# A change to a kernel

A Trainium2 kernel in raw Bass. Each change is traced through the code before it is run; then its result is given, and at the end why.

## The inputs

From the reference program:

~~~python
kernel_name = 'mk_gnn_ffn_d1_gnn_r8_cc42c7'
~~~

The reference program's inputs, by name, type and shape:

~~~text
x: float32 [6250, 256]
src: int32 [100000]
dst: int32 [100000]
L0_gnn_Wsrc: float32 [256, 256]
L0_gnn_bsrc: float32 [256]
L0_gnn_Wdst: float32 [256, 256]
L0_gnn_bdst: float32 [256]
L0_gnn_Wval: float32 [256, 256]
L0_gnn_bval: float32 [256]
L0_gnn_attn: float32 [1, 8, 32]
L0_ffn_gate_w: float32 [256, 16]
L0_ffn_gate_b: float32 [16]
L0_ffn_w1: float32 [16, 256, 512]
L0_ffn_b1: float32 [16, 512]
L0_ffn_w2: float32 [16, 512, 256]
L0_ffn_b2: float32 [16, 256]
L0_ffn_gamma: float32 [256]
L0_ffn_beta: float32 [256]
~~~

## The kernel

This version passes the check below. Parts that the changes do not touch are left out, as marked.

~~~python
from contextlib import ExitStack
import concourse.bass as bass
from concourse import mybir
F32 = mybir.dt.float32
BF16 = mybir.dt.bfloat16
I32 = mybir.dt.int32
U32 = mybir.dt.uint32
ALU = mybir.AluOpType
ACT = mybir.ActivationFunctionType
AX = mybir.AxisListType
P = 128
BIG = 1e38
EPS = 1e-5
def build_gnn_moe(nc, x, src, dst, Wsrc, bsrc, Wdst, bdst, Wval, bval, attn,
                  gate_w, gate_b, w1, b1, w2, b2, gamma, beta, out):
    N, D = x.shape
    E = src.shape[0]
    H = attn.shape[1]
    FH = D // H
    NE, _, F = w1.shape
    KB = D // P
    FB = F // P
    NT = -(-N // P)
    LAST = N - (NT - 1) * P
    J = 4
    R = 4
    COLS = -(-E // (P * R * J)) * R * J
    GROUPS = COLS // J
    REC = D + 2 * H
    ACC = D + H
    M1 = J + 1
    TB = 7
    NBATCH = NT // TB
    S2 = 2 * NT
    WR = 3
    GR = 3
    MT = 2 * (-(-(2 * NT * P + NE * (P - 1)) // (2 * P)))
    assert NT == TB * NBATCH and (NT - 3) % 2 == 0 and GROUPS % R == 0 and D == 256 and F == 512
    with ExitStack() as ctx:
        def sb(name, shape, dt=F32):
            return ctx.enter_context(nc.sbuf_tensor(name, shape, dt))
        def sem(name):
            return ctx.enter_context(nc.semaphore(name))
        def dram(name, shape, dt=F32):
            return nc.dram_tensor(name, shape, dt, kind="Internal").ap()
        sv_table = dram("sv_table", [NT * P, 2 * D])
        d_table = dram("d_table", [NT * P, D])
        records = dram("records", [COLS * P, REC])
        lane_tails = dram("lane_tails", [P + 1, REC])
        expert_in = dram("expert_in", [MT * P, D])
        expert_out = dram("expert_out", [MT * P, D])
        node_x = sb("node_x", [P, NT, D])
        node_h = sb("node_h", [P, NT, D])
        src_all = sb("src_all", [P, COLS + R * J], I32)
        dst_all = sb("dst_all", [P, COLS + R * J], I32)
        same = sb("same", [P, COLS + J])
        minus_low = sb("minus_low", [P, COLS])
        dst_high = sb("dst_high", [P, COLS], BF16)
        pick = sb("pick", [P, COLS + 2 * J])
        span_part = sb("span_part", [P, 1])
        few_nodes = sb("few_nodes", [P, 1], I32)
        idx_src = [sb(f"idx_src{b}", [P, J], I32) for b in range(R)]
        idx_dst = [sb(f"idx_dst{b}", [P, J], I32) for b in range(R)]
        arena = sb("arena", [P, 18200])
        def part(at, *shape):
            n = 1
            for d in shape:
                n *= d
            v = arena[:, at:at + n]
            return v if len(shape) == 1 else v.rearrange("p (a b) -> p a b", a=shape[0])
        sv = [part(b * J * 2 * D, J, 2 * D) for b in range(R)]
        fd = [part(8192 + b * J * D, J, D) for b in range(R)]
        pick_diag = [fd[b][:, 1:3, :].rearrange("p a (n c) -> p (a n) c", c=P) for b in range(R)]
        th = [part(12288, J * D), part(14368, J * D)]
        msg = part(13312, J, ACC)
        rec = [part(16024 + b * J * REC, J, REC) for b in range(2)]
        carry = sb("carry", [P, ACC])
        hot_low = [sb(f"hot_low{b}", [P, J, P], BF16) for b in range(2)]
        hot_high = [sb(f"hot_high{b}", [P, J, NT], BF16) for b in range(2)]
        seg_mask = sb("seg_mask", [P, H * M1 + 1])
        score = sb("score", [P, H, M1])
        fmax = sb("fmax", [P, H * M1])
        smax = sb("smax", [P, H, M1])
        diff = sb("diff", [P, H, M1])
        wgt = sb("wgt", [P, H, M1])
        ident = sb("ident", [P, P])
        iota_p = sb("iota_p", [P, 1])
        iota_f = sb("iota_f", [P, P])
# ... lines 89 to 110 left out
        ZC = MT * D // (GROUPS // R - 1)
        assert ZC * (GROUPS // R - 1) == MT * D and ZC % (2 * R) == 0 and ZC // 2 <= 8 * NT
        zeros = nflag[:, :, :].rearrange("p k t -> p (k t)")[:, 0:ZC // 2]
        psum = ctx.enter_context(nc.psum_tensor("psum", [P, 8 * 512], F32))
# ... lines 115 to 125 left out
        stage = [sv1f[:, 768 * b:768 * b + 768] for b in range(2)]
# ... lines 127 to 152 left out
        W = NE * S2
# ... lines 154 to 184 left out
        sizes = (2, 5, 7, 7, 7, 7, 7, 5, 2)
        assert sum(sizes) == NT and max(sizes) <= TB
        last_batches = [(sum(sizes[:c]), sum(sizes[:c + 1])) for c in range(len(sizes))]
        def gathered_by(c):
            return 16 * 2 * sum(sizes[c % GR:c + 1:GR])
# ... lines 190 to 209 left out
        stage_stored = [sem(f"stage_stored{b}") for b in range(2)]
# ... lines 211 to 279 left out
        gathered = [sem(f"gathered{b}") for b in range(R)]
# ... lines 281 to 291 left out
        span_parts = sem("span_parts")
# ... lines 293 to 299 left out
        hot_used = sem("hot_used")
        def node_tiles(eng, head, tail=None):
            first, steps = 7, 6
            for t in range(first):
                head(t, t % 2, t)
                if tail and t:
                    tail(t - 1, (t - 1) % 2, t - 1)
            assert (NT - first) % steps == 0
            with eng.Fori(0, (NT - first) // steps) as i:
                for k in range(first, first + steps):
                    head(i * steps + k, k % 2, k)
                    if tail:
                        tail(i * steps + (k - 1), (k - 1) % 2, k - 1)
            if tail:
                tail(NT - 1, (NT - 1) % 2, NT - 1)
        def first_pass():
            for c in range(NBATCH + 1):
                for part_of_norm, tiles in ((0, range(0, 2)), (1, range(2, 3)), (2, range(3, 5)), (3, range(5, 7))):
                    if c < NBATCH:
                        yield "norm", part_of_norm, c
                    if c:
                        for k in tiles:
                            yield "tile", None, (c - 1) * TB + k
        def expert_tiles(eng, step):
            first, steps, rest = 4, 6, 2
            def turns_of(i):
                return lambda n, off=0: ((i + off) % n, (i + off) // n)
            def turns_in(p, k):
                return lambda n, off=0: ((k + off) % n, p * (steps // n) + (k + off) // n)
# ... lines 329 to 334 left out
            for i in range(MT - rest, MT):
                step(i, turns_of(i), i, i == MT - 1)
        def edge_groups(eng, head, tail=None):
            for g in range(R):
                head(g, g, g)
                if tail and g:
                    tail(g - 1, g - 1, g - 1)
            with eng.Fori(1, GROUPS // R) as i:
                for b in range(R):
                    head(i * R + b, b, R + b)
                    if tail:
                        tail(i * R + (b - 1) if b else (i - 1) * R + (R - 1), (b - 1) % R, R + b - 1)
            if tail:
                tail(GROUPS - 1, R - 1, GROUPS - 1)
        def by_nodes_a_group(eng, loop):
            eng.wait_ge(span_known, 1)
            few = eng.value_load(few_nodes[0:1, 0:1], min_val=0, max_val=1)
            with eng.If(few == 1):
                loop(True)
            with eng.Else():
                loop(False)
        @block.sync
        def _(sp):
            def load_x(c):
                full = min(TB, (N - c * TB * P) // P)
                sp.dma_start(node_x[:, c * TB:c * TB + full, :],
                             x[c * TB * P:(c * TB + full) * P, :].rearrange("(t p) d -> p t d", p=P)).then_inc(x_loaded[c], 16)
                if full < TB:
                    sp.wait_ge(x_padded, 1)
                    sp.dma_start(node_x[0:LAST, NT - 1, :], x[(NT - 1) * P:N, :]).then_inc(x_loaded[c], 16)
# ... lines 365 to 374 left out
            for c in range(2, NBATCH):
                load_x(c)
            sp.wait_ge(prev_set, 1)
            sp.dma_start(prev_dst[1:P, :], dst[0:(P - 1) * COLS].rearrange("(p j) -> p j", j=COLS)[:, COLS - 1:COLS],
                         allow_slow_non_contiguous=True).then_inc(prev_loaded, 16)
            sp.wait_ge(edges_padded, 2)
            full = E // COLS
            for arr, t in ((src, src_all), (dst, dst_all)):
                for a, z in ((0, 112), (112, full)):
                    sp.dma_start(t[a:z, 0:COLS], arr[a * COLS:z * COLS].rearrange("(p j) -> p j", j=COLS)).then_inc(edges_loaded, 16)
                sp.dma_start(t[full:full + 1, 0:E - full * COLS],
                             arr[full * COLS:E].rearrange("(p j) -> p j", p=1)).then_inc(edges_loaded, 16)
            def store_tile(t, s, least):
                sp.wait_ge(stage_ready, t + 1)
                sp.dma_start(sv_table[bass.ds(t * P, P), :], stage[s][:, 0:2 * D]).then_inc(stage_stored[s], 16)
                sp.dma_start(d_table[bass.ds(t * P, P), :], stage[s][:, 2 * D:3 * D]).then_inc(stage_stored[s], 16)
            node_tiles(sp, store_tile)
            rv = records.rearrange("(p j) r -> p j r", p=P)
            zero_rows = expert_in.rearrange("(p r) d -> p (r d)", p=P)
            sp.wait_ge(zeros_made, 1)
            def store_group(g, b, least):
                sp.wait_ge(side_ready, g + 1)
                sp.wait_ge(rec_ready, g + 1)
                sp.dma_start(rv[:, bass.ds(g * J, J), :], rec[b % 2]).then_inc(rec_stored[b % 2], 16)
                if b == 0 and least >= R:
                    sp.dma_start(zero_rows[:, bass.ds((g - R) * (ZC // R), ZC)].rearrange("p (a z) -> p a z", a=2),
                                 zeros.unsqueeze(1).to_broadcast([P, 2, ZC // 2])).then_inc(zeros_stored, 16)
            edge_groups(sp, store_group)
            for b in range(2):
                sp.wait_ge(rec_stored[b], 16 * (GROUPS // 2))
            sp.wait_ge(tail_ready, 2)
            sp.dma_start(lane_tails[0:P, :], tail_sb).then_inc(tail_stored, 16)
# ... lines 407 to 415 left out
            def load_weights(i, w, least):
                e = sp.value_load(tile_expert[0:1, bass.ds(i, 1)], min_val=0, max_val=NE - 1)
                def load_them():
                    if least >= WR:
                        sp.wait_ge(hidden, i - WR + 1)
                    sp.dma_start(w1_sb[w].unsqueeze(1), w1[bass.ds(e, 1), :, :].rearrange("a (k p) f -> p a k f", p=P)).then_inc(w1_loaded[w], 16)
                    if least >= WR:
                        sp.wait_ge(expert_done, i - WR + 1)
                    sp.dma_start(w2_sb[w].unsqueeze(1), w2[bass.ds(e, 1), :, :].rearrange("a (k p) f -> p a k f", p=P)).then_inc(w2_loaded[w], 16)
                if least < WR:
                    load_them()
                else:
                    before = sp.value_load(tile_expert[0:1, bass.ds(i - WR, 1)], min_val=0, max_val=NE - 1)
                    with sp.If(e != before):
                        load_them()
# ... lines 431 to 439 left out
            def load_tok(i, b, again):
                if again:
                    sp.wait_ge(tok_turned, i - 1)
                sp.dma_start(tok[b], expert_in[bass.ds(i * P, P), :]).then_inc(tok_loaded[b], 16)
            load_tok(0, 0, False)
            def load_expert(i, turns, least, last):
                if not last:
                    load_tok(i + 1, turns(2, 1)[0], least >= 1)
                if least >= WR:
                    load_weights(i, turns(WR)[0], least)
            expert_tiles(sp, load_expert)
            for c, (a, z) in enumerate(last_batches):
                sp.wait_ge(out_ready, c + 1)
                full = min(z, N // P) - a
                sp.dma_start(out[a * P:(a + full) * P, :].rearrange("(t p) d -> p t d", p=P),
                             got[c % GR][0][:, 0:full, :]).then_inc(out_stored[c % GR], 16)
# ... lines 456 to 461 left out
        def _(pool):
            pool.memset(node_x[:, NT - 1, :], 0.0).then_inc(x_padded, 1)
            pool.memset(src_all[:, COLS - 352:], 0).then_inc(edges_padded, 1)
            pool.memset(dst_all[:, COLS - 352:], N).then_inc(edges_padded, 1)
            pool.memset(ident[:, :], 0.0).then_inc(consts_made, 1)
            pool.iota(iota_f[:, :], pattern=[[1, P]], base=0, channel_multiplier=0,
                      allow_small_or_imprecise_dtypes=True).then_inc(consts_made, 1)
# ... lines 469 to 475 left out
            pool.wait_ge(attn_masked, 1)
            pool.affine_select(out=attn_head[:, :, :], in_=attn_head[:, :, :], compare_op=ALU.is_ge, fill=0.0,
                               base=0, pattern=[[P, KB], [-FH, H]], channel_multiplier=1).then_inc(attn_masked, 1)
            pool.wait_ge(attn_masked, 2)
            pool.affine_select(out=attn_head[:, :, :], in_=attn_head[:, :, :], compare_op=ALU.is_ge, fill=0.0,
                               base=FH - 1, pattern=[[-P, KB], [FH, H]], channel_multiplier=-1).then_inc(attn_masked, 1)
            pool.memset(prev_dst[:, :], -1).then_inc(prev_set, 1)
            pool.wait_ge(consts_made, 7)
            pool.affine_select(out=upper[:, :], in_=upper[:, :], compare_op=ALU.is_ge, fill=0.0,
                               base=0, pattern=[[1, P]], channel_multiplier=-1).then_inc(consts_made, 1)
            pool.affine_select(out=head_of[:, :], in_=head_of[:, :], compare_op=ALU.is_ge, fill=0.0,
                               base=0, pattern=[[1, D]], channel_multiplier=-FH).then_inc(consts_made, 1)
            pool.wait_ge(consts_made, 9)
            pool.affine_select(out=head_of[:, :], in_=head_of[:, :], compare_op=ALU.is_ge, fill=0.0,
                               base=FH - 1, pattern=[[-1, D]], channel_multiplier=FH).then_inc(consts_made, 1)
            pool.affine_select(out=ident[:, :], in_=ident[:, :], compare_op=ALU.not_equal, fill=1.0,
                               base=0, pattern=[[-1, P]], channel_multiplier=1).then_inc(consts_made, 1)
            pool.wait_ge(stage_stored[0], 16 * 2 * ((NT + 1) // 2))
            pool.wait_ge(stage_stored[1], 16 * 2 * (NT // 2))
            def gather_edges(few):
                def gather_group(g, b, least):
                    pool.wait_ge(idx_ready, g + 1)
                    pool.sem_inc(gathers_issued, 1)
                    for j in range(J):
                        pool.indirect_dma_start(sv[b][:, j, :], None, sv_table,
                                                bass.IndirectOffsetOnAxis(idx_src[b][:, j:j + 1], 0)).then_inc(gathered[b], 16)
                    for j in (0, J - 1) if few else range(J):
                        pool.indirect_dma_start(fd[b][:, j, :], None, d_table,
                                                bass.IndirectOffsetOnAxis(idx_dst[b][:, j:j + 1], 0)).then_inc(gathered[b], 16)
                edge_groups(pool, gather_group)
            by_nodes_a_group(pool, gather_edges)
            pool.wait_ge(node_idx_ready, 2)
            for b in range(2):
                pool.wait_ge(rec_stored[b], 16 * (GROUPS // 2))
            pool.wait_ge(tail_stored, 32)
            for c in range(NBATCH):
                b = c % 2
                if c >= 2:
                    pool.wait_ge(node_used, c - 1)
                for k in range(TB):
                    t = c * TB + k
                    pool.indirect_dma_start(node_rec[b][:, k, :], None, records,
                                            bass.IndirectOffsetOnAxis(idx_last[:, t:t + 1], 0)).then_inc(node_gathered[b], 16)
                    pool.indirect_dma_start(node_car[b][:, k, :], None, lane_tails,
                                            bass.IndirectOffsetOnAxis(idx_tail[:, t:t + 1], 0)).then_inc(node_gathered[b], 16)
            pool.wait_ge(slot_ready, 1)
            pool.wait_ge(zeros_stored, 16 * (GROUPS // R - 1))
            for t in range(NT):
                for s in (t, NT + t):
                    pool.indirect_dma_start(expert_in, bass.IndirectOffsetOnAxis(slot[:, s:s + 1], 0),
                                            node_h[:, t, :], None).then_inc(tokens_sent[t // TB], 16)
            for b in range(2):
                pool.wait_ge(eout_stored[b], 16 * (MT // 2))
            for c, (a, z) in enumerate(last_batches):
# ... lines 530 to 532 left out
                for k in range(z - a):
                    for h in range(2):
                        s = h * NT + a + k
                        pool.indirect_dma_start(got[b][h][:, k, :], None, expert_out,
                                                bass.IndirectOffsetOnAxis(slot[:, s:s + 1], 0)).then_inc(out_gathered[b], 16)
        @block.tensor
        def _(pe):
            pe.wait_ge(consts_made, 11)
            pe.wait_ge(weights_loaded, 16 * 3)
            for m in range(3):
                for k in range(KB):
                    for o in range(2):
                        ins = pe.transpose(bank[2 * m + k][:, o * P:(o + 1) * P],
                                           w_raw[:, 2 * m + o, k * P:(k + 1) * P], ident[:, :])
                    ins.then_inc(w_turned, 1)
            pe.wait_ge(w_kept, 6)
            def turn_tile(t, s, least):
                if least >= 2:
                    pe.wait_ge(hT_ready, t - 1)
                pe.wait_ge(row_ready, t + 1)
                for k in range(KB):
                    ins = pe.transpose(bank[s][:, k * P:(k + 1) * P], h_row[s][:, k * P:(k + 1) * P], ident[:, :])
                ins.then_inc(h_turned, 1)
            def project_tile(t, s, least):
                pe.wait_ge(hT_ready, t + 1)
                if least >= 2:
                    pe.wait_ge(stage_ready, t - 1)
                for k in range(KB):
                    pe.matmul(bank[2 + 2 * s][:, :], hT[s][:, k, :], wT[:, k, 0:2 * D], start=(k == 0), stop=(k == KB - 1))
                for k in range(KB):
                    ins = pe.matmul(bank[3 + 2 * s][:, 0:D], hT[s][:, k, :], wT[:, k, 2 * D:3 * D],
                                    start=(k == 0), stop=(k == KB - 1))
                ins.then_inc(projected, 1)
            node_tiles(pe, turn_tile, project_tile)
            pe.wait_ge(span_parts, 1)
            pe.matmul(bank[7][:, 0:1], ones[:, :], span_part[:, :], start=True, stop=True).then_inc(span_summed, 1)
            def turn_group(g, b, few, least):
                q = b % 2
                if least >= 2:
                    pe.wait_ge(silu_ready, g - 1)
                if few:
                    pe.wait_ge(pick_ready, g + 1)
                rows = J + 2 if few else 2 * J
                pe.wait_ge(gathered[b], (g - b) * (16 * rows // R) + 16 * rows)
                for j in range(J):
                    for k in range(KB):
                        to = zT4[q][:, j, k, :]
                        pe.matmul(to, sv[b][:, j, k * P:(k + 1) * P], ident[:, :],
                                  is_transpose=True, start=True, stop=False)
                        if few and j in (1, 2):
                            pe.matmul(to, fd[b][:, 0, k * P:(k + 1) * P], pick_diag[b][:, 2 * j - 2, :],
                                      start=False, stop=False)
                            ins = pe.matmul(to, fd[b][:, J - 1, k * P:(k + 1) * P], pick_diag[b][:, 2 * j - 1, :],
                                            start=False, stop=True)
                        else:
                            ins = pe.matmul(to, fd[b][:, j, k * P:(k + 1) * P], ident[:, :],
                                            is_transpose=True, start=False, stop=True)
                ins.then_inc(z_ready, 1)
            def count_degrees(g, b, first):
                pe.wait_ge(hot_ready, g + 1)
                pe.wait_ge(low_ready, g + 1)
                for j in range(J):
                    ins = pe.matmul(degree_ps, hot_low[b % 2][:, j, :], hot_high[b % 2][:, j, :],
                                    start=(first and j == 0), stop=False, skip_group_check=True)
                ins.then_inc(hot_used, 1)
            def score_group(g, b, least):
                q = b % 2
                if least >= 2:
                    pe.wait_ge(score_read, g - 1)
                pe.wait_ge(silu_ready, g + 1)
                for j in range(J):
                    for k in range(KB):
                        ins = pe.matmul(score_ps[q][:, j * H:(j + 1) * H], th[q][:, (j * KB + k) * P:(j * KB + k + 1) * P],
                                        attn_head[:, k, :], start=(k == 0), stop=(k == KB - 1))
                ins.then_inc(scored, 1)
                if least >= 1:
                    count_degrees(g - 1, b - 1, least == 1)
            def score_edges(few):
                edge_groups(pe, lambda g, b, least: turn_group(g, b, few, least), score_group)
                count_degrees(GROUPS - 1, R - 1, False)
            by_nodes_a_group(pe, score_edges)
            pe.wait_ge(degrees_kept, 1)
            pe.matmul(bank[7][:, 0:NT], upper[:, :], nflag[:, 0, :], start=True, stop=True)
            pe.matmul(bank[7][:, 64:64 + NT], ones[:, :], nflag[:, 0, :], start=True, stop=True).then_inc(degrees_summed, 1)
            pe.wait_ge(rec_ready, GROUPS)
            pe.wait_ge(side_ready, GROUPS)
            pe.wait_ge(chain_ready, 1)
            tail = rec[1][:, J - 1, :]
            pe.transpose(bank[0][0:H, 0:P], tail[:, ACC:REC], ident[:, :])
            pe.transpose(bank[0][0:H, P:2 * P], tail[:, D:ACC], ident[:, :])
            pe.transpose(bank[0][:, 2 * P:3 * P], chain_wide, ident[:, :])
            for k in range(KB):
                ins = pe.transpose(bank[1][:, k * P:(k + 1) * P], tail[:, k * P:(k + 1) * P], ident[:, :])
            ins.then_inc(tails_turned, 1)
            pe.wait_ge(lane_factors, 1)
# ... lines 628 to 633 left out
            pe.transpose(bank[4][:, D:D + H], lane_den, ident[0:H, 0:H])
            pe.transpose(bank[4][:, ACC:REC], lane_max, ident[0:H, 0:H]).then_inc(tails_back, 1)
            pe.wait_ge(gate_loaded, 32)
            for c in range(NBATCH):
# ... lines 638 to 680 left out
            def turn(i, turns, again):
                b, before = turns
                if again:
                    pe.wait_ge(tokT_ready, i - 1)
                pe.wait_ge(tok_loaded[b], before * 16 + 16)
                for k in range(KB):
                    ins = pe.transpose(bank[b][:, k * P:(k + 1) * P], tok[b][:, k * P:(k + 1) * P], ident[:, :])
                ins.then_inc(tok_turned, 1)
            def first_layer(i, b, weights, again):
                w, before = weights
                pe.wait_ge(tokT_ready, i + 1)
                pe.wait_ge(w1_loaded[w], before * 16 + 16)
                if again:
                    pe.wait_ge(hidT_ready, i - 1)
                for f in range(FB):
                    for k in range(KB):
                        ins = pe.matmul(bank[2 + b][:, f * P:(f + 1) * P], w1_sb[w][:, k, f * P:(f + 1) * P],
                                        tokT[b][:, k, :], start=(k == 0), stop=(k == KB - 1))
                ins.then_inc(hidden, 1)
            def second_layer(i, b, weights, again):
                w, before = weights
                pe.wait_ge(hidT_ready, i + 1)
                pe.wait_ge(w2_loaded[w], before * 16 + 16)
                if again:
                    pe.wait_ge(eout_ready, i - 1)
                for f in range(FB):
                    ins = pe.matmul(bank[4 + b][:, 0:D], hidT[b][:, f, :], w2_sb[w][:, f, :],
                                    start=(f == 0), stop=(f == FB - 1))
                ins.then_inc(expert_done, 1)
            turn(0, (0, 0), False)
            pe.wait_ge(base_ready, NBATCH)
            def expert_step(i, turns, least, last):
                if not last:
                    turn(i + 1, turns(2, 1), least >= 1)
                first_layer(i, turns(2)[0], turns(WR), least >= 2)
                if least >= 1:
                    second_layer(i - 1, turns(2, -1)[0], turns(WR, -1), least >= 3)
# ... lines 718 to 720 left out
        def _(act):
            def keep_weights():
                for n in range(6):
                    m, k = n // 2, n % 2
                    act.wait_ge(w_turned, n + 1)
                    act.copy(wT[:, k, m * D:(m + 1) * D], bank[n][:, 0:D]).then_inc(w_kept, 1)
            def keep_row(t):
                s = t % 2
                if t >= 2:
                    act.wait_ge(h_turned, t - 1)
                act.wait_ge(h_normed, t + 1)
                act.copy(h_row[s], node_h[:, t, :]).then_inc(row_ready, 1)
            def keep_hT(t):
                s = t % 2
                if t >= 2:
                    act.wait_ge(projected, t - 1)
                act.wait_ge(h_turned, t + 1)
                act.copy(hT[s].rearrange("p k c -> p (k c)"), bank[s][:, 0:2 * P]).then_inc(hT_ready, 1)
            act.wait_ge(consts_made, 4)
            roots = 0
            def take_root(at):
                tiles = slice(at * TB, (at + 1) * TB)
                act.activation(sd[:, tiles], mv[:, tiles, 1], ACT.Sqrt, bias=epsc[:, 0:1]).then_inc(sd_ready, 1)
            def keep_tile(t):
                keep_row(t)
                if t:
                    keep_hT(t - 1)
            for c in range(NBATCH + 1):
                for k in range(TB):
                    if c:
                        keep_tile((c - 1) * TB + k)
                    if c < NBATCH and k in (2, 5):
                        roots += 1
                        act.wait_ge(var_ready, roots)
                        take_root(c)
                        if roots == 2:
                            keep_weights()
            keep_hT(NT - 1)
            def place_picks(g, b):
                for n in range(J):
                    ins = act.activation(pick_diag[b][:, n, :], ident[:, :], ACT.Copy,
                                         scale=pick[:, bass.ds(g * J + n, 1)])
                ins.then_inc(pick_ready, 1)
            def tanh_group(g, b, few, least):
                q = b % 2
                if least >= 2:
                    act.wait_ge(scored, g - 1)
                act.wait_ge(z_ready, g + 1)
                act.activation(th[q], zT[q], ACT.Tanh, scale=0.5).then_inc(tanh_ready, 1)
                if few:
                    place_picks(g + 2, (b + 2) % R)
            def exp_group(g, b, least):
                q = b % 2
                if least >= 2:
                    act.wait_ge(rec_stored[q], (g - q) * 8)
                act.wait_ge(diff_ready, g + 1)
                act.activation(wgt[:, :, :], diff[:, :, :], ACT.Exp).then_inc(wgt_ready, 1)
# ... lines 778 to 780 left out
                for j in range(J):
                    ins = act.activation(hot_low[q][:, j, :], iota_f[:, :], ACT.Square,
                                         bias=minus_low[:, bass.ds(g * J + j, 1)])
                ins.then_inc(squares_ready, 1)
                act.wait_ge(squares_ready, g + 1)
                act.activation(hot_low[q][:, :, :], hot_low[q][:, :, :], ACT.Relu, scale=-2.0, bias=ones[:, 0:1]).then_inc(low_ready, 1)
            def weigh_edges(few):
                if few:
                    act.wait_ge(consts_made, 11)
                    for g in range(2):
                        place_picks(g, g)
                edge_groups(act, lambda g, b, least: tanh_group(g, b, few, least), exp_group)
            by_nodes_a_group(act, weigh_edges)
            act.wait_ge(lane_moves, 1)
            act.activation(lane_exp, lane_exp, ACT.Exp).then_inc(lane_moved, 1)
            for c in range(NBATCH + 1):
                if c < NBATCH:
                    act.wait_ge(moves_ready, c + 1)
                    act.activation(moved, moves, ACT.Exp).then_inc(moved_ready, 1)
                    act.wait_ge(u_ready, c + 1)
                    act.activation(u_th, u_sb, ACT.Tanh, scale=0.5).then_inc(u_tanh, 1)
                if c:
                    tiles = slice((c - 1) * TB, c * TB)
# ... lines 804 to 817 left out
            def keep_tokT(i, b, again):
                if again:
                    act.wait_ge(hidden, i - 1)
                act.wait_ge(tok_turned, i + 1)
                act.copy(tokT[b].rearrange("p k c -> p (k c)"), bank[b][:, 0:2 * P]).then_inc(tokT_ready, 1)
            keep_tokT(0, 0, False)
            def store_eout(i, b):
                act.wait_ge(eout_ready, i + 1)
                act.dma_start(expert_out[bass.ds(i * P, P), :], eout[b]).then_inc(eout_stored[b], 16)
            def act_step(i, turns, least, last):
                b = turns(2)[0]
# ... lines 829 to 833 left out
                for f in range(FB):
                    ins = act.activation(hidT[b][:, f, :], bank[2 + b][:, f * P:(f + 1) * P], ACT.Relu,
                                         bias=b1_of[:, f, bass.ds(i, 1)])
                ins.then_inc(hidT_ready, 1)
                if least >= 2:
# ... lines 839 to 847 left out
        def _(dve):
            n0 = [0]
            def link(ins):
                n0[0] += 1
                ins.then_inc(p0, 1)
                dve.wait_ge(p0, n0[0])
            def tile_stats(v, tiles):
                for t in tiles:
                    ins = dve.bn_stats(stats[:, t, :], v[:, t, :])
                link(ins)
                for t in tiles:
                    ins = dve.bn_aggr(mv[:, t, :], stats[:, t, :])
                ins.then_inc(var_ready, 1)
            def normalize(v, to, tiles, roots):
                dve.wait_ge(sd_ready, roots)
                link(dve.reciprocal(rstd[:, tiles.start:tiles.stop], sd[:, tiles.start:tiles.stop]))
                for t in tiles:
                    ins = dve.tensor_scalar(to[:, t, :], v[:, t, :], mv[:, t, 0:1], rstd[:, t:t + 1],
                                            ALU.subtract, ALU.mult)
                return ins
            def add_bias(t):
                s = t % 2
                dve.wait_ge(projected, t + 1)
                if t >= 2:
                    dve.wait_ge(stage_stored[s], t // 2 * 32)
                dve.tensor_tensor(stage[s][:, 0:2 * D], bank[2 + 2 * s][:, :], bias3[:, 0:2 * D], ALU.add)
                dve.tensor_tensor(stage[s][:, 2 * D:3 * D], bank[3 + 2 * s][:, 0:D], bias3[:, 2 * D:3 * D],
                                  ALU.add).then_inc(stage_ready, 1)
            def edge_flags():
                dve.wait_ge(edges_loaded, 16 * 6)
                link(dve.memset(same[:, 0:1], 0.0))
                link(dve.memset(same[:, COLS:], 0.0))
                link(dve.tensor_tensor(same[:, 1:COLS], dst_all[:, 1:COLS], dst_all[:, 0:COLS - 1], ALU.is_equal))
                yield
                low_f = thf[:, 0:COLS]
                low_i = low_f.bitcast(I32)
                link(dve.tensor_single_scalar(low_i, dst_all[:, 0:COLS], P - 1, op=ALU.bitwise_and))
                yield
                link(dve.tensor_copy(minus_low[:, :], low_i))
                link(dve.tensor_scalar(minus_low[:, :], minus_low[:, :], -1.0, None, ALU.mult))
                yield
                link(dve.tensor_single_scalar(low_i, dst_all[:, 0:COLS], 7, op=ALU.arith_shift_right))
                link(dve.tensor_copy(dst_high[:, :], low_i))
                yield
                dve.wait_ge(consts_made, 11)
                link(dve.tensor_copy(iota_bf[:, :], iota_f[:, :]))
                dve.wait_ge(consts_loaded, 16 * 4)
                dve.wait_ge(attn_masked, 3)
                link(dve.tensor_tensor(attn_head[:, :, :], attn_head[:, :, :],
                                       attn_col[:, :].unsqueeze(2).to_broadcast([P, KB, H]), ALU.mult))
                link(dve.memset(seg_mask[:, :], -BIG))
                link(dve.memset(smax[:, :, :], 0.0))
                link(dve.memset(rec[1], 0.0))
                yield
                dve.wait_ge(prev_loaded, 16)
                dve.tensor_tensor(nflag[:, 1, 0:1], dst_all[:, 0:1], prev_dst[:, :], ALU.is_equal)
                link(dve.tensor_reduce(nflag[:, 2, 0:1], same[:, 1:COLS], AX.X, ALU.min))
                link(dve.tensor_tensor(chain[:, :], nflag[:, 1, 0:1], nflag[:, 2, 0:1], ALU.mult))
                yield
                s4 = same[:, 0:COLS].rearrange("p (g j) -> p g j", j=J)
                p4 = pick[:, 0:COLS].rearrange("p (g j) -> p g j", j=J)
                link(dve.tensor_copy(p4[:, :, 0], s4[:, :, 1]))
                link(dve.tensor_tensor(p4[:, :, 2], s4[:, :, 1], s4[:, :, 2], ALU.mult))
                yield
                for k in (0, 2):
                    link(dve.tensor_scalar(p4[:, :, k + 1], p4[:, :, k], -1.0, 1.0, ALU.mult, ALU.add))
                yield
                link(dve.memset(pick[:, COLS:], 0.0))
                link(dve.tensor_tensor(low_f[:, 0:GROUPS], s4[:, :, 1], s4[:, :, 2], ALU.add))
                link(dve.tensor_tensor(low_f[:, 0:GROUPS], low_f[:, 0:GROUPS], s4[:, :, 3], ALU.add))
                link(dve.tensor_reduce(span_part[:, :], low_f[:, 0:GROUPS], AX.X, ALU.min))
                dve.tensor_scalar(span_part[:, :], span_part[:, :], 2.0, None, ALU.is_ge).then_inc(span_parts, 1)
                dve.memset(zeros, 0.0).then_inc(zeros_made, 1)
                yield
            flags = edge_flags()
            for kind, piece, at in first_pass():
                if kind == "tile":
                    if at == 0:
                        dve.wait_ge(consts_loaded, 16 * 4)
                    add_bias(at)
                    if at >= NT - 9:
                        next(flags)
                    continue
                tiles = range(at * TB, (at + 1) * TB)
                if piece == 0:
                    dve.wait_ge(x_loaded[at], 16 if at < NBATCH - 1 else 32)
                    tile_stats(node_x, tiles)
                elif piece == 1:
                    link(normalize(node_x, node_h, tiles, 2 * at + 1))
                elif piece == 2:
                    tile_stats(node_h, tiles)
                else:
                    normalize(node_h, node_h, tiles, 2 * at + 2).then_inc(h_normed, TB)
            dve.wait_ge(span_summed, 1)
            link(dve.tensor_scalar(few_nodes[:, :], bank[7][:, 0:1], P - 0.5, None, ALU.is_ge))
            dve.drain().then_inc(span_known, 1)
            dve.wait_ge(stage_stored[0], 16 * 2 * ((NT + 1) // 2))
            dve.wait_ge(stage_stored[1], 16 * 2 * (NT // 2))
            for b in range(R):
                link(dve.tensor_copy(idx_src[b][:, :], src_all[:, b * J:(b + 1) * J]))
                dve.tensor_copy(idx_dst[b][:, :], dst_all[:, b * J:(b + 1) * J]).then_inc(idx_ready, 1)
            dve.wait_ge(idx_ready, R)
            def silu_group(g, b):
                q = b % 2
                dve.wait_ge(tanh_ready, g + 1)
                dve.scalar_tensor_tensor(out=th[q], in0=th[q], scalar=1.0, in1=zT[q],
                                         op0=ALU.add, op1=ALU.mult).then_inc(silu_ready, 1)
            STEPS = 2 + 4 + J + 3
            n = [0]
            def mark(ins):
                n[0] += 1
                ins.then_inc(e0, 1)
                return n[0]
            def done(g, count):
                dve.wait_ge(e0, g * STEPS + 2 + count)
            def cols(v, at, n):
                return v[:, bass.ds(at, n)]
            def open_group(g):
                mark(dve.tensor_scalar(seg_mask[:, 0:H * M1].rearrange("p (h j) -> p h j", h=H)[:, :, 1:M1],
                                       cols(same, g * J, J).unsqueeze(1).to_broadcast([P, H, J]),
                                       BIG, -BIG, ALU.mult, ALU.add))
                mark(dve.tensor_copy(score[:, :, 0:1], smax[:, :, J:M1]))
            def maxima_group(g, b, least):
# ... lines 971 to 977 left out
                at = mark(dve.tensor_tensor_scan(fmax[:, :], seg_mask[:, 0:H * M1],
                                                 score[:, :, :].rearrange("p h j -> p (h j)"), 0.0, ALU.add, ALU.max))
                done(g, at)
                if least >= 1:
                    dve.wait_ge(side_ready, g)
                at = mark(dve.tensor_tensor_scan(smax[:, :, :].rearrange("p h j -> p (h j)")[:, ::-1],
                                                 seg_mask[:, 1:H * M1 + 1][:, ::-1],
                                                 fmax[:, ::-1], 0.0, ALU.add, ALU.max))
                done(g, at)
                dve.tensor_tensor(diff[:, :, :], score[:, :, :], smax[:, :, :], ALU.subtract).then_inc(diff_ready, 1)
            def sum_group(g, b, least):
                q = b % 2
# ... lines 990 to 1006 left out
                def high_half(a, z):
                    return dve.tensor_tensor(hot_high[q][:, a:z, :],
                                             iota_bf[:, 0:NT].unsqueeze(1).to_broadcast([P, z - a, NT]),
                                             cols(dst_high, col + a, z - a).unsqueeze(2).to_broadcast([P, z - a, NT]),
                                             ALU.is_equal)
                mark(high_half(0, J // 2))
                for j in range(J):
# ... lines 1014 to 1023 left out
                    if j == 1:
                        mark(dve.tensor_copy(idx_src[b][:, :], cols(src_all, col + R * J, J)))
                        dve.tensor_copy(idx_dst[b][:, :], cols(dst_all, col + R * J, J)).then_inc(idx_ready, 1)
                    if j == 2:
                        dve.wait_ge(diff_ready, g + 1)
                        open_group(g + 1)
                assert n[0] == STEPS, n[0]
            def edge_step(g, b, least):
                if least >= 1:
                    maxima_group(g - 1, (b - 1) % R, least - 1)
                silu_group(g, b)
                if least >= 1:
                    sum_group(g - 1, (b - 1) % R, least - 1)
# ... lines 1037 to 1039 left out
            sum_group(GROUPS - 1, R - 1, GROUPS - 1)
            dve.wait_ge(rec_ready, GROUPS)
            m0 = [0]
            def link1(ins):
                m0[0] += 1
                ins.then_inc(p1, 1)
                dve.wait_ge(p1, m0[0])
            deg, cum, tot, incl, start, last, lane, has = (nflag[:, k, :] for k in range(8))
            dve.wait_ge(hot_used, GROUPS)
            dve.wait_ge(zeros_stored, 16 * (GROUPS // R - 1))
            dve.tensor_copy(deg, bank[6][:, 0:NT]).then_inc(degrees_kept, 1)
            link1(dve.tensor_copy(chain_wide, chain[:, 0:1].to_broadcast([P, P])))
# ... lines 1052 to 1080 left out
            link1(dve.tensor_tensor(lane_exp[:, P + 1:2 * P], lane_max[:, 0:P - 1], lane_max[:, 1:P], ALU.subtract))
            dve.tensor_scalar(lane_exp[:, P:2 * P], lane_exp[:, P:2 * P], 0.0, None, ALU.min).then_inc(lane_moves, 1)
            dve.wait_ge(lane_moved, 1)
            dve.tensor_tensor(lane_exp[:, P:2 * P], lane_exp[:, P:2 * P], chainT[0:H, :], ALU.mult).then_inc(lane_factors, 1)
# ... lines 1085 to 1100 left out
            def link2(ins):
                k0[0] += 1
                ins.then_inc(p2, 1)
                dve.wait_ge(p2, k0[0])
            def join(c):
# ... lines 1106 to 1109 left out
                dve.tensor_tensor(moves[:, :, 0:H], own[:, :, ACC:REC], nmax, ALU.subtract)
                dve.tensor_tensor(moves[:, :, H:2 * H], before[:, :, ACC:REC], nmax, ALU.subtract).then_inc(moves_ready, 1)
                dve.wait_ge(moved_ready, c + 1)
                dve.tensor_tensor(own[:, :, D:ACC], own[:, :, D:ACC], moved[:, :, 0:H], ALU.mult)
# ... lines 1114 to 1126 left out
            def residual(c):
                dve.wait_ge(u_tanh, c + 1)
                link1(dve.scalar_tensor_tensor(out=u_th, in0=u_th, scalar=1.0, in1=u_sb, op0=ALU.add, op1=ALU.mult))
                v = node_x[:, c * TB:(c + 1) * TB, :]
                dve.scalar_tensor_tensor(out=v, in0=u_th, scalar=0.5, in1=v, op0=ALU.mult, op1=ALU.add).then_inc(x2_ready, 1)
                dve.wait_ge(x2_ready, c + 1)
                for t in range(c * TB, (c + 1) * TB):
                    ins = dve.bn_stats(stats[:, t, :], node_x[:, t, :])
                link1(ins)
                for t in range(c * TB, (c + 1) * TB):
                    ins = dve.bn_aggr(mv[:, t, :], stats[:, t, :])
                ins.then_inc(y_var_ready, 1)
            def expert_input(c):
                dve.wait_ge(y_sd_ready, c + 1)
                link1(dve.reciprocal(rstd[:, c * TB:(c + 1) * TB], sd[:, c * TB:(c + 1) * TB]))
                for t in range(c * TB, (c + 1) * TB):
                    ins = dve.tensor_scalar(node_h[:, t, :], node_x[:, t, :], mv[:, t, 0:1], rstd[:, t:t + 1],
                                            ALU.subtract, ALU.mult)
                ins.then_inc(y_ready, 1)
# ... lines 1146 to 1170 left out
            link2(dve.tensor_copy(ones_bf[:, :], ones[:, :]))
            dve.tensor_tensor(top_w[:, 1, :], top8[:, :, 1], top8[:, :, 0], ALU.subtract).then_inc(gap_ready, 1)
            for k in range(2):
                ins = dve.tensor_copy(choice[:, k, :], top8_at[:, :, k])
# ... lines 1175 to 1223 left out
            link2(dve.tensor_copy(tile_expert[:, :], tile_of))
            dve.tensor_scalar(e_hot, tile_of[0:NE, :], iota_p[0:NE, 0:1], None, ALU.is_equal).then_inc(e_hot_ready, 1)
            c3 = fd1f[:, 0:NT * NE].rearrange("p (e t) -> p e t", e=NE)
            c4 = fd1f[:, NT * NE:2 * NT * NE].rearrange("p (e t) -> p e t", e=NE)
# ... lines 1228 to 1242 left out
            def keep_eout(i, turns, least, last):
                b, before = turns(2)
                dve.wait_ge(expert_done, i + 1)
                if least >= 2:
                    dve.wait_ge(eout_stored[b], before * 16)
                dve.tensor_copy(eout[b], bank[4 + b][:, 0:D]).then_inc(eout_ready, 1)
# ... lines 1249 to 1281 left out
_NAMES = {"x": "x", "src": "src", "dst": "dst", "Wsrc": "L0_gnn_Wsrc", "bsrc": "L0_gnn_bsrc", "Wdst": "L0_gnn_Wdst",
# ... lines 1283 to 1285 left out
def kernel(**inputs):
# ... lines 1287 to 1291 left out
    for short, name in _NAMES.items():
        a = _np.ascontiguousarray(inputs[name])
        arrays[f"in_{short}"] = a
        args[short] = nc.dram_tensor(f"in_{short}", a.shape, mybir.dt.from_np(a.dtype), kind="ExternalInput").ap()
    shape = inputs["x"].shape
    out = nc.dram_tensor("out_0", shape, F32, kind="ExternalOutput").ap()
# ... lines 1298 to 1301 left out
~~~

## The check

Each version is built for the chip and then run in the instruction-level simulator with its race detector on. The run must end, and the outputs must be finite and agree with the reference within bounds. A version can fail by a data race, a semaphore race, a deadlock, NaN or inf, wrong values, a read of memory that it has not written, or a refusal by the build. The simulator fills memory that was never written with NaN and refuses most reads of bytes that still belong to an earlier tile.

## Change 1, to the kernel above

~~~diff
--- before.py
+++ after.py
@@ -45,6 +45,7 @@
             return nc.dram_tensor(name, shape, dt, kind="Internal").ap()
         sv_table = dram("sv_table", [NT * P, 2 * D])
         d_table = dram("d_table", [NT * P, D])
+        d_pairs = dram("d_pairs", [NT * P, 2 * D])
         records = dram("records", [COLS * P, REC])
         lane_tails = dram("lane_tails", [P + 1, REC])
         expert_in = dram("expert_in", [MT * P, D])
@@ -56,7 +57,8 @@
         same = sb("same", [P, COLS + J])
         minus_low = sb("minus_low", [P, COLS])
         dst_high = sb("dst_high", [P, COLS], BF16)
-        pick = sb("pick", [P, COLS + 2 * J])
+        PK = 2 * (J - 1)
+        pick = sb("pick", [P, (GROUPS + 2) * PK])
         span_part = sb("span_part", [P, 1])
         few_nodes = sb("few_nodes", [P, 1], I32)
         idx_src = [sb(f"idx_src{b}", [P, J], I32) for b in range(R)]
@@ -70,7 +72,11 @@
             return v if len(shape) == 1 else v.rearrange("p (a b) -> p a b", a=shape[0])
         sv = [part(b * J * 2 * D, J, 2 * D) for b in range(R)]
         fd = [part(8192 + b * J * D, J, D) for b in range(R)]
-        pick_diag = [fd[b][:, 1:3, :].rearrange("p a (n c) -> p (a n) c", c=P) for b in range(R)]
+        more_diag = sb("more_diag", [P, 2, PK - J, P])
+        def pick_diag(b, n):
+            if n < J:
+                return fd[b][:, 2 + n // 2, (n % 2) * P:(n % 2 + 1) * P]
+            return more_diag[:, b % 2, n - J, :]
         th = [part(12288, J * D), part(14368, J * D)]
         msg = part(13312, J, ACC)
         rec = [part(16024 + b * J * REC, J, REC) for b in range(2)]
@@ -388,6 +394,11 @@
                 sp.wait_ge(stage_ready, t + 1)
                 sp.dma_start(sv_table[bass.ds(t * P, P), :], stage[s][:, 0:2 * D]).then_inc(stage_stored[s], 16)
                 sp.dma_start(d_table[bass.ds(t * P, P), :], stage[s][:, 2 * D:3 * D]).then_inc(stage_stored[s], 16)
+                sp.dma_start(d_pairs[bass.ds(t * P, P), 0:D], stage[s][:, 2 * D:3 * D]).then_inc(stage_stored[s], 16)
+                if least == 0:
+                    sp.dma_start(d_pairs[0:P - 1, D:2 * D], stage[s][1:P, 2 * D:3 * D]).then_inc(stage_stored[s], 16)
+                else:
+                    sp.dma_start(d_pairs[bass.ds(t * P - 1, P), D:2 * D], stage[s][:, 2 * D:3 * D]).then_inc(stage_stored[s], 16)
             node_tiles(sp, store_tile)
             rv = records.rearrange("(p j) r -> p j r", p=P)
             zero_rows = expert_in.rearrange("(p r) d -> p (r d)", p=P)
@@ -490,8 +501,8 @@
                                base=FH - 1, pattern=[[-1, D]], channel_multiplier=FH).then_inc(consts_made, 1)
             pool.affine_select(out=ident[:, :], in_=ident[:, :], compare_op=ALU.not_equal, fill=1.0,
                                base=0, pattern=[[-1, P]], channel_multiplier=1).then_inc(consts_made, 1)
-            pool.wait_ge(stage_stored[0], 16 * 2 * ((NT + 1) // 2))
-            pool.wait_ge(stage_stored[1], 16 * 2 * (NT // 2))
+            pool.wait_ge(stage_stored[0], 16 * 4 * ((NT + 1) // 2))
+            pool.wait_ge(stage_stored[1], 16 * 4 * (NT // 2))
             def gather_edges(few):
                 def gather_group(g, b, least):
                     pool.wait_ge(idx_ready, g + 1)
@@ -499,7 +510,11 @@
                     for j in range(J):
                         pool.indirect_dma_start(sv[b][:, j, :], None, sv_table,
                                                 bass.IndirectOffsetOnAxis(idx_src[b][:, j:j + 1], 0)).then_inc(gathered[b], 16)
-                    for j in (0, J - 1) if few else range(J):
+                    if few:
+                        pool.indirect_dma_start(fd[b][:, 0:2, :].rearrange("p a d -> p (a d)"), None, d_pairs[0:NT * P - 1, :],
+                                                bass.IndirectOffsetOnAxis(idx_dst[b][:, 0:1], 0)).then_inc(gathered[b], 16)
+                        return
+                    for j in range(J):
                         pool.indirect_dma_start(fd[b][:, j, :], None, d_table,
                                                 bass.IndirectOffsetOnAxis(idx_dst[b][:, j:j + 1], 0)).then_inc(gathered[b], 16)
                 edge_groups(pool, gather_group)
@@ -572,17 +587,17 @@
                     pe.wait_ge(silu_ready, g - 1)
                 if few:
                     pe.wait_ge(pick_ready, g + 1)
-                rows = J + 2 if few else 2 * J
+                rows = J + 1 if few else 2 * J
                 pe.wait_ge(gathered[b], (g - b) * (16 * rows // R) + 16 * rows)
                 for j in range(J):
                     for k in range(KB):
                         to = zT4[q][:, j, k, :]
                         pe.matmul(to, sv[b][:, j, k * P:(k + 1) * P], ident[:, :],
                                   is_transpose=True, start=True, stop=False)
-                        if few and j in (1, 2):
-                            pe.matmul(to, fd[b][:, 0, k * P:(k + 1) * P], pick_diag[b][:, 2 * j - 2, :],
+                        if few and j:
+                            pe.matmul(to, fd[b][:, 0, k * P:(k + 1) * P], pick_diag(b, 2 * j - 2),
                                       start=False, stop=False)
-                            ins = pe.matmul(to, fd[b][:, J - 1, k * P:(k + 1) * P], pick_diag[b][:, 2 * j - 1, :],
+                            ins = pe.matmul(to, fd[b][:, 1, k * P:(k + 1) * P], pick_diag(b, 2 * j - 1),
                                             start=False, stop=True)
                         else:
                             ins = pe.matmul(to, fd[b][:, j, k * P:(k + 1) * P], ident[:, :],
@@ -757,9 +772,9 @@
                             keep_weights()
             keep_hT(NT - 1)
             def place_picks(g, b):
-                for n in range(J):
-                    ins = act.activation(pick_diag[b][:, n, :], ident[:, :], ACT.Copy,
-                                         scale=pick[:, bass.ds(g * J + n, 1)])
+                for n in range(PK):
+                    ins = act.activation(pick_diag(b, n), ident[:, :], ACT.Copy,
+                                         scale=pick[:, bass.ds(g * PK + n, 1)])
                 ins.then_inc(pick_ready, 1)
             def tanh_group(g, b, few, least):
                 q = b % 2
@@ -869,7 +884,7 @@
                 s = t % 2
                 dve.wait_ge(projected, t + 1)
                 if t >= 2:
-                    dve.wait_ge(stage_stored[s], t // 2 * 32)
+                    dve.wait_ge(stage_stored[s], t // 2 * 64)
                 dve.tensor_tensor(stage[s][:, 0:2 * D], bank[2 + 2 * s][:, :], bias3[:, 0:2 * D], ALU.add)
                 dve.tensor_tensor(stage[s][:, 2 * D:3 * D], bank[3 + 2 * s][:, 0:D], bias3[:, 2 * D:3 * D],
                                   ALU.add).then_inc(stage_ready, 1)
@@ -905,18 +920,20 @@
                 link(dve.tensor_tensor(chain[:, :], nflag[:, 1, 0:1], nflag[:, 2, 0:1], ALU.mult))
                 yield
                 s4 = same[:, 0:COLS].rearrange("p (g j) -> p g j", j=J)
-                p4 = pick[:, 0:COLS].rearrange("p (g j) -> p g j", j=J)
-                link(dve.tensor_copy(p4[:, :, 0], s4[:, :, 1]))
-                link(dve.tensor_tensor(p4[:, :, 2], s4[:, :, 1], s4[:, :, 2], ALU.mult))
+                p6 = pick[:, 0:GROUPS * PK].rearrange("p (g n) -> p g n", n=PK)
+                d4 = dst_all[:, 0:COLS].rearrange("p (g j) -> p g j", j=J)
+                link(dve.tensor_copy(p6[:, :, 0], s4[:, :, 1]))
+                for j in range(2, J):
+                    link(dve.tensor_tensor(p6[:, :, 2 * j - 2], p6[:, :, 2 * j - 4], s4[:, :, j], ALU.mult))
                 yield
-                for k in (0, 2):
-                    link(dve.tensor_scalar(p4[:, :, k + 1], p4[:, :, k], -1.0, 1.0, ALU.mult, ALU.add))
+                for j in range(1, J):
+                    link(dve.tensor_scalar(p6[:, :, 2 * j - 1], p6[:, :, 2 * j - 2], -1.0, 1.0, ALU.mult, ALU.add))
                 yield
-                link(dve.memset(pick[:, COLS:], 0.0))
-                link(dve.tensor_tensor(low_f[:, 0:GROUPS], s4[:, :, 1], s4[:, :, 2], ALU.add))
-                link(dve.tensor_tensor(low_f[:, 0:GROUPS], low_f[:, 0:GROUPS], s4[:, :, 3], ALU.add))
-                link(dve.tensor_reduce(span_part[:, :], low_f[:, 0:GROUPS], AX.X, ALU.min))
-                dve.tensor_scalar(span_part[:, :], span_part[:, :], 2.0, None, ALU.is_ge).then_inc(span_parts, 1)
+                link(dve.memset(pick[:, GROUPS * PK:], 0.0))
+                link(dve.tensor_tensor(low_i[:, 0:GROUPS], d4[:, :, J - 1], d4[:, :, 0], ALU.subtract))
+                link(dve.tensor_copy(low_f[:, GROUPS:2 * GROUPS], low_i[:, 0:GROUPS]))
+                link(dve.tensor_reduce(span_part[:, :], low_f[:, GROUPS:2 * GROUPS], AX.X, ALU.max))
+                dve.tensor_scalar(span_part[:, :], span_part[:, :], 1.0, None, ALU.is_le).then_inc(span_parts, 1)
                 dve.memset(zeros, 0.0).then_inc(zeros_made, 1)
                 yield
             flags = edge_flags()
@@ -941,8 +958,8 @@
             dve.wait_ge(span_summed, 1)
             link(dve.tensor_scalar(few_nodes[:, :], bank[7][:, 0:1], P - 0.5, None, ALU.is_ge))
             dve.drain().then_inc(span_known, 1)
-            dve.wait_ge(stage_stored[0], 16 * 2 * ((NT + 1) // 2))
-            dve.wait_ge(stage_stored[1], 16 * 2 * (NT // 2))
+            dve.wait_ge(stage_stored[0], 16 * 4 * ((NT + 1) // 2))
+            dve.wait_ge(stage_stored[1], 16 * 4 * (NT // 2))
             for b in range(R):
                 link(dve.tensor_copy(idx_src[b][:, :], src_all[:, b * J:(b + 1) * J]))
                 dve.tensor_copy(idx_dst[b][:, :], dst_all[:, b * J:(b + 1) * J]).then_inc(idx_ready, 1)
~~~

### Trace

**Step 1. The diff, hunk by hunk.**
- New DRAM tensor `d_pairs [NT*P, 2*D]`.
- `PK = 6`. `pick` becomes `[P, (GROUPS+2)*6]`.
- `more_diag [P,2,2,P]` is new. `pick_diag(b, n)` uses `fd[b]` rows 2 and 3 for n = 0..3, and `more_diag[:, b%2]` for n = 4, 5.
- `store_tile` issues four DMAs per tile instead of two, all on `stage_stored[s]`.
- Pool waits for 16*4 per tile. In the few branch one gather fills `fd[b]` rows 0 and 1 from `d_pairs[0:NT*P-1]`.
- `turn_group` uses `rows = J + 1`, and every j > 0 uses picks.
- `place_picks` makes six diagonals.
- `add_bias` waits `t // 2 * 64`.
- `edge_flags` builds `p6` and a new span test. The late DVE waits use 16*4.

**Step 2. Dimensions.** `sum(sizes)` is 49, so NT = 49. `part(13312, J, ACC)` ends at or before 14368, and `rec` ends at 18200 if REC = 272, so H = 8. The padding memsets start at `COLS - 352`. COLS = 784 with E = 100000 fits them: 100000 - 127*784 = 432 = 784 - 352. Then GROUPS = 196. N lies from 6145 to 6272.

**Step 3. Which bytes of `d_pairs` are written?** Row r should hold d[r] and d[r+1]. Tile 0 writes left rows 0..127 and right rows 0..126 from `stage[s][1:P]`. Tile 1 writes right rows 127..254. Loop tile 7 has `bass.ds(7*128 - 1, P)`, rows 895..1022. Tile 48 writes right rows 6143..6270. Only the right half of row 6271 stays unwritten, and `d_pairs[0:NT*P - 1, :]` leaves that row out. The right-half writes of successive tiles are disjoint. `least == 0` occurs only for t = 0, since `node_tiles` passes t for 0..6 and then k of 7..12.

**Step 4. Can an index exceed 6270?** Real destinations are below N, and padding is N. An out-of-range access needs N ≥ 6271. `load_x` has a partial last tile over a zeroed `node_x[:, NT - 1, :]`. N = 6250 in the printed inputs; only the top two values of its range would break the bound. Padding rows are projected and stored like the others, so they are finite.

**Step 5. `stage_stored` counts.** Each tile adds 64 to slot t%2. For t = 2 the DVE waits for 64, exactly tile 0's four transfers; for t = 3 it is 64 on slot 1; for t = 48 it is 24*64 = 1536. The next tile on a slot cannot be stored before `stage_ready`, so no later DMA can fill the count. The finals are 64*25 = 1600 on slot 0 and 64*24 = 1536 on slot 1. Pool and DVE both wait for these. The Trainium skill's DMA page says only full counts mean landed data, and these are full counts. Pool's gathers of `d_pairs` and its overwrites of `sv[1]` and `sv[2]`, where `stage` lives, are therefore ordered.

**Step 6. `gathered` counts.** The few branch issues four source gathers plus one pair gather, 80 per group. PE waits `(g - b) * (16*5//4) + 80`: 80 for g = 0..3; for g = 4, 4*20 + 80 = 160; for g = 195, b = 3, 192*20 + 80 = 3920 = 49*80. Exact. The other branch still issues 8 gathers and waits with rows = 8. The early `return` sits inside `if few`, after the source gathers.

**Step 7. Shape of the pair gather.** Rows 0 and 1 of `fd[b]` are contiguous in each partition, 512 floats. The source row is 512 floats, at offset zero. Dimensions agree, and the dtype is F32 on both sides.

**Step 8. Do diagonals collide with gathers or with PE?** The gather writes floats 0..511 of `fd[b]`; n = 0..3 uses 512..1023. These are disjoint. `place_picks(g + 2)` runs after `act.wait_ge(z_ready, g + 1)`. Its fd target was last read for group g-2, and PE finishes in order. `more_diag[:, b%2]` is shared by g and g+2; its last reader is group g, which that wait covers. For g = 0 and 1 the two halves are fresh. PE reads after `pick_ready >= g + 1`: the first two calls raise it to 2, and call g+2 to g+3. The increment is on the last of six activations in strict FIFO.

**Step 9. The first diagonals newly write row 3 of `fd[0]` and `fd[1]`. Could an earlier occupant still be read?** Arena aliases are partly left out. ACT enters after `span_known`; the DVE gives that after all `add_bias` calls and after `span_summed`, which follows every projection on PE. `stage` lies in `sv1f`, outside fd, so the stores still in flight are untouched. At the tail, groups 196 and 197 go to `fd[0]` and `fd[1]`, before the last `exp_group`. The DVE passes the last sums only after that `wgt_ready`, so the printed `fd1f` reuse is later.

**Step 10. Pick values.** p6[0] = same1, p6[2] = same1*same2, p6[4] = same1*same2*same3. Each `link` waits before the next, so the chained product reads settled values. The odd entries are one minus these. For destinations a, a, a+1, a+1 the weights are 1, 0, 0 on d[a], and 0, 1, 1 on d[a+1]. Both are right. For a, a+1, a+1, a+1 all products are 0 and row 1 is used, also right, although same2 = 1.

**Step 11. Is the span test sufficient?** It takes the maximum of dst[3] - dst[0] and asks for ≤ 1. This needs ascending order, on which the segment and last-edge logic already rests. A gap of 2 turns few off and the full gather runs. The padded lane changes over at column 432, a group boundary. Integers below 2^24 stay exact in the DVE. Difference and copy use columns 0..195 and 196..391 of `low_f`, within 784, with links between. The generator still yields nine times, matching t = 40..48.

**Step 12. `pick` bounds.** The last read is group 197, columns 1182..1187, of 198*6 = 1188. The memset covers 1176 onward.

**Step 13. PSUM accumulation.** For j = 3 the sequence becomes an fp32 transpose with start, then two matmuls without start, as for j = 1 and 2. The Trainium skill's PSUM page says an fp32 transpose sets the written bits, so both matmuls add. Each region finishes before the next start clears the bank's bits. j = 0 keeps the transpose of row 0, which is d[dst0]. All PE operands are fp32 in SBUF.

**Step 14. Space.** Growth is 1584 B for `pick` (3168 to 4752) and 2048 B for `more_diag`, 3632 B in all. Node arrays and arena alone take 173152 B. Many allocations are left out, so no total can be formed; this remains a risk.

**Step 15. Weighing.** No printed line gives a race, count error or unwritten read. The riskiest new access is the pair gather, closed by the slice `d_pairs[0:NT * P - 1, :]` together with the 16*4 waits. Next come the unseen SBUF total and hidden users of the arena. The forecast is that the version passes.

Verdict before the run: it passes the check (chance of passing: 83 in 100).

### Result

The version passed the check.

## Why change 1 passed

A near version was refused by the build:

~~~text
AssertionError: indirect_dma_start: the indexed AP [[512, 6272], [1, 256]] (in_ when in_offset is given, out when out_offset is given) must be contiguous. The chip reads each indexed row at base + index * (product of the sizes after the offset axis) and ignores the AP's strides. Index a contiguous view instead, for example flatten the tensor and multiply the indices by the real row stride.
  line 360, in by_nodes_a_group: loop(False)
  line 518, in gather_edges: edge_groups(pool, gather_group)
  line 344, in edge_groups: head(g, g, g)
  line 516, in gather_group: pool.indirect_dma_start(fd[b][:, j, :], None, d_pairs[:, 0:D],
~~~

From that version to this one (the hunks that bear on the fault; 3 others are left out):

~~~diff
--- before.py
+++ after.py
@@ -45,4 +45,5 @@
             return nc.dram_tensor(name, shape, dt, kind="Internal").ap()
         sv_table = dram("sv_table", [NT * P, 2 * D])
+        d_table = dram("d_table", [NT * P, D])
         d_pairs = dram("d_pairs", [NT * P, 2 * D])
         records = dram("records", [COLS * P, REC])
@@ -393,4 +394,5 @@
                 sp.wait_ge(stage_ready, t + 1)
                 sp.dma_start(sv_table[bass.ds(t * P, P), :], stage[s][:, 0:2 * D]).then_inc(stage_stored[s], 16)
+                sp.dma_start(d_table[bass.ds(t * P, P), :], stage[s][:, 2 * D:3 * D]).then_inc(stage_stored[s], 16)
                 sp.dma_start(d_pairs[bass.ds(t * P, P), 0:D], stage[s][:, 2 * D:3 * D]).then_inc(stage_stored[s], 16)
                 if least == 0:
@@ -510,9 +512,9 @@
                                                 bass.IndirectOffsetOnAxis(idx_src[b][:, j:j + 1], 0)).then_inc(gathered[b], 16)
                     if few:
-                        pool.indirect_dma_start(fd[b][:, 0:2, :].rearrange("p a d -> p (a d)"), None, d_pairs,
+                        pool.indirect_dma_start(fd[b][:, 0:2, :].rearrange("p a d -> p (a d)"), None, d_pairs[0:NT * P - 1, :],
                                                 bass.IndirectOffsetOnAxis(idx_dst[b][:, 0:1], 0)).then_inc(gathered[b], 16)
                         return
                     for j in range(J):
-                        pool.indirect_dma_start(fd[b][:, j, :], None, d_pairs[:, 0:D],
+                        pool.indirect_dma_start(fd[b][:, j, :], None, d_table,
                                                 bass.IndirectOffsetOnAxis(idx_dst[b][:, j:j + 1], 0)).then_inc(gathered[b], 16)
                 edge_groups(pool, gather_group)
~~~

The place most easily broken is the indexed operand of the `indirect_dma_start` calls in `gather_edges`. The rule comes from the builder's message: the indexed AP must be contiguous, because the chip reads each row at base + index * (product of the sizes after the offset axis) and ignores the AP's strides.

The near version had no `d_table`. Its full branch gathered from `d_pairs[:, 0:D]`, AP `[[512, 6272], [1, 256]]`. Rows lie 512 floats apart, but the computed multiplier would be 256, so index i would land at float 256·i instead of 512·i. The build traces both branches of `by_nodes_a_group`, so `loop(False)` is refused whatever the data select.

Here that branch keeps `d_table`, shape `[NT * P, D]`, whose row pitch equals its row size. The few branch reads `d_pairs[0:NT * P - 1, :]`: whole 512-float rows from offset zero, still contiguous, with multiplier 512.

The dedicated `d_table` store makes four DMAs a tile. The counts follow: `t // 2 * 64` before stage reuse, and `16 * 4` for the finals, 1600 and 1536. The slice also leaves out row 6271, whose right half no printed store writes.

The trace in hindsight. The forecast was right. Step 7 came closest, with "The source row is 512 floats, at offset zero", but it named no contiguity rule and checked only the pair gather; step 6 only counted the other branch.

Step 2's "N lies from 6145 to 6272" is one too wide at the top. The DVE waits for 32 on the last `x_loaded`, which needs `full < TB`, so N is at most 6271. Step 4's "only the top two values" therefore shrinks to 6271 alone.

COLS = 784 rests on E = 100000, which the printed inputs give. Step 9 leans on left-out alias and `wgt_ready` lines, and step 14 could form no total. The pass settles, for the build and simulator, the space doubt and the index bound for the tested inputs.

To carry over. When an indirect gather is pointed at a wider or merged table, check that the indexed view is contiguous, so that its row pitch equals the product of the sizes after the offset axis, in every branch the build traces.
